# A change to a kernel

A Trainium2 kernel in raw Bass. Each change is traced through the code before it is run; then its result is given, and at the end why.

## The inputs

From the reference program:

~~~python
kernel_name = 'mk_metaformer_d1_conv_nchw512_r4_4e329b'
~~~

The reference program's inputs, by name, type and shape:

~~~text
x: float32 [4, 128, 32, 32]
L0_conv_w_scale1: float32 [32, 128, 1, 1]
L0_conv_gn1_g: float32 [32]
L0_conv_gn1_b: float32 [32]
L0_conv_w_cata: float32 [9, 32, 3, 3]
L0_conv_w_catb: float32 [9, 32, 3, 3]
L0_conv_w_catc: float32 [9, 32, 3, 3]
L0_conv_w_catd: float32 [9, 32, 3, 3]
L0_conv_w_scale2: float32 [32, 160, 1, 1]
L0_conv_gn2_g: float32 [32]
L0_conv_gn2_b: float32 [32]
L0_conv_w_scale3: float32 [128, 32, 1, 1]
L0_conv_gn3_g: float32 [128]
L0_conv_gn3_b: float32 [128]
L0_ffn_gate_w: float32 [8, 128]
L0_ffn_w1: float32 [8, 512, 128]
L0_ffn_b1: float32 [8, 512]
L0_ffn_w2: float32 [8, 128, 512]
L0_ffn_b2: float32 [8, 128]
~~~

## The kernel

This version passes the check below. Parts that the changes do not touch are left out, as marked.

~~~python
from contextlib import ExitStack
import concourse.bass as bass
import numpy as np
from concourse import mybir
from concourse.alu_op_type import AluOpType as ALU
ACT = mybir.ActivationFunctionType
F32 = mybir.dt.float32
F16 = mybir.dt.float16
I32 = mybir.dt.int32
U32 = mybir.dt.uint32
AX_X = mybir.AxisListType.X
P = 128
B, C, HH, WW = 4, 128, 32, 32
HW = HH * WW
T = B * HW
CI = 32
KK = 9
# ... lines 18 to 20 left out
WP = HH + 2 * PAD
HALF = HW // 2
RH = HH // 2
PT = HW // P
# ... lines 25 to 33 stand in the diff
SF = 2.0 ** 12
COLS = {}
def _cols():
# ... lines 37 to 51 stand in the diff
    base = COLS["ident"][0]
    def put(name, value, rows=P):
        a, b = COLS[name]
        c32[:rows, a - base:b - base] = value
    put("ident", np.eye(P))
    put("avg", 1.0 / C)
    put("group", np.kron(np.eye(C // 4), np.full((4, 4), 0.25)))
    fold = np.zeros((2, P // 2, B * KK))
    for pair in range(2):
        for w in range(2):
# ... lines 62 to 80 stand in the diff
    with ctx:
        def sb(name, shape, dt=F32):
            return ctx.enter_context(nc.sbuf_tensor(name, shape, dt))
        def sem(name):
            return ctx.enter_context(nc.semaphore(name))
        X = sb("X", [P, T])
# ... lines 87 to 93 stand in the diff
        WCB = sb("WCB", [P, KK, ND, P // 2], F16)
        W2B = sb("W2B", [P, 5, P])
        W3Z = sb("W3Z", [P, B, P])
        MV = sb("MV", [P, 4, HW])
        MSQ, VAR, LOG = MV[:, 0, :], MV[:, 1, :], MV[:, 2:4, :]
        Z = sb("Z", [P, HW])
        RX = sb("RX", [P, 2 * WP * WP])
        XD = RX[:, 0:WP * WP].rearrange("p (h w) -> p h w", w=WP)
        XP = [RX[:, (2 + i) * WP * WP // 2:(3 + i) * WP * WP // 2].bitcast(F16).rearrange("p (h w) -> p h w", w=WP)
# ... lines 103 to 105 left out
        XTL = RX[:, 0:TT * (C + E)].rearrange("p (t n) -> p t n", t=TT)
        st = sb("st", [P, 2, 6])
        aff = sb("aff", [P, 16])
        FE = sb("FE", [P, 2, PT * B * KK])
# ... lines 110 to 116 stand in the diff
        NROW = C
        XN = SCR[:, TT * C:TT * C + TT * NROW].rearrange("p (t n) -> p t n", n=NROW)
        XSQ = PR[:, 0:T // HW, :].rearrange("p a n -> p (a n)")
        Y2 = Z
        Y3_BANK = (0, 2, 6, 0)
        TOKEN_BANK = (5, 2, 3)
        OHN = 16
        OHR = SCR[:, 0:TT * C].bitcast(F16).rearrange("p (m r n) -> p m r n", r=P, n=OHN)
        OHQ = PR[:, :, :].rearrange("p a n -> p (a n)")[:, 0:3 * TT * NQ].bitcast(F16).rearrange(
            "p (m v q n) -> p m v q n", v=3, q=NQ, n=OHN)
        WIDE = RX[:, TT * (C + E):2 * WP * WP].bitcast(F16)
        IOTA_R = WIDE[:, 0:P * OHN].rearrange("p (r n) -> p r n", n=OHN)
        YIN = SCR[:, 0:2 * TT * C].rearrange("p (j t c) -> p j t c", j=2, c=C)
        CMB = PR[:, 0:2, :].rearrange("p s (i n) -> p s i n", n=C)
        OUT = PR[:, 2:4, :]
        st3 = sb("st3", [P, B, 2, 6])
        mv3 = sb("mv3", [P, 10, B])
        st4 = sb("st4", [P, TT, 6])
        ts = sb("ts", [P, 4, TT])
        gw = sb("gw", [P, 9, TT])
# ... lines 137 to 160 stand in the diff
        def prm_(name):
            a, b = COLS[name]
            return prm[:, a:b]
        def k16_(name):
            a, b = C16[name]
            return k16[:, a:b]
        def bank(i, n=512):
            return PS[:, i, 0:n]
        def banks2(i):
            return PS[:, i:i + 2, :].rearrange("p a n -> p (a n)")
# ... lines 171 to 194 left out
        oh_done, ohp_done, wide_done, gscale_done = sem("oh_done"), sem("ohp_done"), sem("wide_done"), sem("gscale_done")
# ... lines 196 to 201 left out
        tstat_done, tvar_done, tstd_done, taff_done = sem("tstat_done"), sem("tvar_done"), sem("tstd_done"), sem("taff_done")
        xn_done, rows_out = sem("xn_done"), [sem(f"rows_out{b}") for b in range(B)]
        gsub_done, gexp_done = sem("gsub_done"), sem("gexp_done")
        mask_done, rank_done = sem("mask_done"), sem("rank_done")
# ... lines 206 to 218 stand in the diff
        dve_step, pool_step = sem("dve_step"), sem("pool_step")
        out_done = [sem(f"out_done{b}") for b in range(B)]
        pool_held = sem("pool_held")
        PLAN = ('SsDssEsss', 'SsDssEsss', 'SsDssEsss', 'SPsPsDsPE')
# ... lines 223 to 241 left out
                if kind == "P":
                    ACCUMULATE.append((2 * n + 3 + h, d, n, h))
                if n % KK == KK - 1:
                    ACCUMULATE.append((2 * n + h + (14 if d < ND - 1 else 4), d, "S", h))
# ... lines 246 to 260 stand in the diff
            sp.dma_start(prm[:, :], small).then_inc(small_in, 16)
            for b in (1, 3):
                sp.dma_start(X[:, b * HW:(b + 1) * HW], x[b]).then_inc(x_in[b], 16)
            sp.dma_start(WALL[:, 0:E // 2, :], experts[:, 0:E // 2, :]).then_inc(w_in[0], 16)
            for b in range(B):
                sp.wait_ge(xn_done, PT * (b + 1))
                sp.dma_start(xr[b * HW:(b + 1) * HW, :].rearrange("(i p) n -> p i n", p=P),
                             XN[:, b * PT:(b + 1) * PT, :]).then_inc(rows_out[b], 16)
# ... lines 269 to 279 stand in the diff
                    sp.dma_start(out[b][:, h * HALF:(h + 1) * HALF],
                                 OUT[:, b % 2, h * HALF:(h + 1) * HALF]).then_inc(out_done[b], 16)
            for b in range(B):
                sp.wait_ge(out_done[b], 32)
        @block.gpsimd
        def _(pool):
# ... lines 286 to 288 left out
            for d in range(ND):
                for n in range(d * KK, (d + 1) * KK):
                    if PLAN[d][n % KK] == "s":
# ... lines 292 to 294 left out
                        nc.gpsimd.tensor_tensor(SUM2[:, d % 2, :], SUM2[:, d % 2, :], product_buffer(n),
                                                ALU.add).then_inc(ring_used, 1)
            steps = [0]
            def chain(ins):
                steps[0] += 1
                ins.then_inc(pool_step, 1)
                pool.wait_ge(pool_step, steps[0])
            def token_variance(b):
# ... lines 303 to 310 left out
                nc.gpsimd.tensor_scalar(ts[:, 1, s], ts[:, 1, s], 1.0 / C, LN_T_EPS, ALU.mult,
                                        ALU.add).then_inc(tvar_done, 1)
# ... lines 313 to 315 left out
                nc.gpsimd.tensor_tensor(nb[:, s], ts[:, 2, s], rN[:, s], ALU.mult).then_inc(taff_done, 1)
            pool.wait_ge(logit_done, ND)
            nc.gpsimd.tensor_copy(IOTA_R, k16_("iota").unsqueeze(2).to_broadcast([P, P, OHN])).then_inc(wide_done, 1)
            s = slice(HW, 2 * HW)
            pool.wait_ge(r3_done, 2)
            nc.gpsimd.tensor_tensor(X[:, s], X[:, s], R3[:, 1, :], ALU.add).then_inc(x1_done[1], 1)
# ... lines 322 to 324 left out
            nc.gpsimd.tensor_tensor(gw[:, 2, :], gw[:, 2, :], rN, ALU.mult).then_inc(gscale_done, 1)
            pool.wait_ge(gexp_done, 1)
            nc.gpsimd.tensor_scalar(gw[:, 4, :], gw[:, 3, :], 1.0, None, ALU.add).then_inc(gscale_done, 1)
            pool.wait_ge(gates_done, 1)
            nc.gpsimd.tensor_tensor(gates[:, 1, :], gw[:, 3, :], gates[:, 0, :], ALU.mult).then_inc(gates_done, 1)
            for b in range(B):
                pool.wait_ge(rows_out[b], 16)
            def gather(q):
                if q >= NR and q % 2 == 0:
                    pool.wait_ge(xt_done, (q - NR) // 2 + 1)
                    pool.sem_inc(pool_held, 1)
                nc.gpsimd.indirect_dma_start(GX[:, q % NR, :], None, xr, bass.IndirectOffsetOnAxis(
                    ap=dsti[:, 1, q:q + 1].bitcast(U32), axis=0)).then_inc(g_in[q % NR], 16)
            def scatter(q):
                if q % 2 == 0:
# ... lines 340 to 357 stand in the diff
            def inverse_std(out_, var, done):
                steps[0] += 1
                nc.scalar.activation(out_, var, ACT.Ln).then_inc(ln_done, 1)
                act.wait_ge(ln_done, steps[0])
                nc.scalar.activation(out_, out_, ACT.Exp, scale=-0.5).then_inc(done, 1)
            nc.scalar.preload_act_table_set("natural_log_exp_and_others")
            for b in (0, 2):
                act.dma_start(X[:, b * HW:(b + 1) * HW], x[b]).then_inc(x_in[b], 16)
            act.dma_start(k16[:, :], c16).then_inc(c16_in, 16)
            act.dma_start(WALL[:, E // 2:E, :], experts[:, E // 2:E, :]).then_inc(w_in[1], 16)
            for b in range(B):
                act.wait_ge(x_in[b], 16)
                nc.scalar.activation(XSQ[:, b * HW:(b + 1) * HW], X[:, b * HW:(b + 1) * HW],
                                     ACT.Square).then_inc(xsq_done, 1)
            for h in range(2):
                act.wait_ge(mean_done, h + 1)
                nc.scalar.activation(MSQ[:, h * HALF:(h + 1) * HALF], bank(h), ACT.Square).then_inc(mean2_done, 1)
# ... lines 375 to 382 left out
            nc.scalar.activation(XD[(slice(None),) + inner], plane(Z[:, :]), ACT.Relu,
                                 bias=aff[:, 5:6], scale=aff[:, 4:5]).then_inc(xd_done, 1)
            r = HI[1]
            nc.scalar.activation(XP[1][(r,) + inner], plane(Z[r, :]), ACT.Relu,
                                 bias=aff[r, 7:8], scale=aff[r, 6:7]).then_inc(xh_done, 1)
            def evacuate_logits(d):
# ... lines 389 to 391 left out
                for h in range(2):
                    nc.scalar.activation(LOG[:, d % 2, h * HALF:(h + 1) * HALF], PS[:, h, :],
                                         ACT.Copy, scale=1.0 / (SX * SW)).then_inc(log_done, 1)
            def exponential(d):
# ... lines 396 to 398 left out
                nc.scalar.activation(FHL[:, d, :, 0], FE[:, d % 2, :], ACT.Copy).then_inc(fhi_done, 1)
            def evacuate_filters(d):
                act.wait_ge(ft_done, d + 1)
                nc.scalar.activation(FT[0:8 * KK, d, :], PS[0:8 * KK, 5, :].bitcast(F16), ACT.Copy).then_inc(ftc_done, 1)
# ... lines 403 to 409 left out
            nc.scalar.activation(Y2[:, :], banks2(6), ACT.Relu, bias=aff[:, 5:6], scale=aff[:, 4:5]).then_inc(y2_done, 1)
            def relu3(images):
                part = slice(images[0], images[-1] + 1)
# ... lines 413 to 415 left out
                for b in images:
                    nc.scalar.activation(R3[:, b, :], banks2(Y3_BANK[b]), ACT.Relu,
                                         bias=mv3[:, 8, b:b + 1], scale=mv3[:, 7, b:b + 1]).then_inc(r3_done, 1)
            def evacuate_tokens(b, groups=range(PT // 2)):
                for g in (b * PT // 2 + i for i in groups):
                    act.wait_ge(tok_done, g + 1)
                    nc.scalar.activation(XTL[:, 2 * g:2 * g + 2, :].rearrange("p a n -> p (a n)"),
                                         PS[:, TOKEN_BANK[g % 3], 0:2 * (C + E)], ACT.Copy).then_inc(tokc_done, 1)
# ... lines 424 to 426 left out
            def token_norm(b, tiles=range(PT)):
                act.wait_ge(taff_done, b + 1)
                for t in (b * PT + i for i in tiles):
                    nc.scalar.activation(XN[:, t, 0:C], XTL[:, t, 0:C], ACT.Identity, bias=nb[:, t:t + 1],
                                         scale=rN[:, t:t + 1]).then_inc(xn_done, 1)
# ... lines 432 to 437 left out
            for i in range(PT // 2):
# ... lines 439 to 444 left out
            nc.scalar.activation(gw[:, 3, :], gw[:, 2, :], ACT.Exp).then_inc(gexp_done, 1)
            act.wait_ge(gscale_done, 2)
            nc.scalar.activation(gw[:, 4, :], gw[:, 4, :], ACT.Ln).then_inc(gexp_done, 1)
            act.wait_ge(gexp_done, 2)
# ... lines 449 to 477 stand in the diff
                        t = b * PT + h * PT // 2 + i
                        last = nc.scalar.activation(GY[:, (n % 2) * PT // 2 + i, :], YIN[:, 0, t, :], ACT.Copy,
                                                    scale=gates[:, 0, t:t + 1])
                    last.then_inc(gated_done, 1)
        @block.vector
        def _(dve):
            steps = [0]
            def chain(ins):
# ... lines 486 to 491 stand in the diff
            dve.wait_ge(wmean_done, 1)
            nc.vector.tensor_tensor(WC1[:, :], prm_("w1"), bank(7, CI), ALU.subtract).then_inc(wc_ready, 1)
            nc.vector.tensor_tensor(RG[:, P:P + E], prm_("gate"), PS[:, 7, CI:CI + E], ALU.subtract).then_inc(wc_ready, 1)
            chain(nc.vector.tensor_scalar(WCS[:, 0, :], prm_("wcat"), SW, None, ALU.mult))
            chain(nc.vector.scalar_tensor_tensor(WCS[:, 1, :], prm_("wcat"), SW, WCS[:, 0, :], ALU.mult, ALU.subtract))
            dve.wait_ge(zero_done, 6)
            for b in range(B):
# ... lines 499 to 503 left out
                w2 = prm_("w2").rearrange("p (s o) -> p s o", s=5)
                nc.vector.tensor_copy(W2B[rows, 0, b * CI:(b + 1) * CI], w2[rows, 0, :]).then_inc(w2b_ready, 1)
                nc.vector.tensor_scalar(W2B[rows, 1:5, b * CI:(b + 1) * CI], w2[rows, 1:5, :], 1.0 / SF, None,
                                        ALU.mult).then_inc(w2b_ready, 1)
                nc.vector.tensor_copy(W3Z[rows, b, :], prm_("w3")[rows, :]).then_inc(w3z_ready, 1)
            for h in range(2):
# ... lines 510 to 512 left out
                nc.vector.scalar_tensor_tensor(VAR[:, s], bank(4 + h), LN_C_EPS, MSQ[:, s], ALU.add,
                                               ALU.subtract).then_inc(var_done, 1)
# ... lines 515 to 522 left out
            nc.vector.tensor_scalar(aff[:, 1:2], aff[:, 1:2], GN_EPS, None, ALU.add).then_inc(gvar_done, 1)
# ... lines 524 to 527 left out
            nc.vector.tensor_scalar(aff[:, 6:8], aff[:, 4:6], SX, None, ALU.mult).then_inc(gaff_done, 1)
# ... lines 529 to 531 left out
            for i in range(2):
# ... lines 533 to 535 left out
                nc.vector.scalar_tensor_tensor(XP[i][(LO[i],) + inner], XD[r], SX, XP[i][r], ALU.mult,
                                               ALU.subtract).then_inc(xl_done, 1)
            def softmax(d, step):
# ... lines 539 to 541 left out
                if step == 0:
                    dve.wait_ge(tlog_done, d + 1)
                    nc.vector.tensor_reduce(m, tl, AX_X, ALU.max).then_inc(fmax_done, 1)
                if step == 1:
                    dve.wait_ge(fmax_done, d + 1)
                    nc.vector.tensor_tensor(fe, tl, wide, ALU.subtract).then_inc(fsub_done, 1)
                if step == 2:
                    dve.wait_ge(fexp_done, d + 1)
                    nc.vector.tensor_reduce(m, fe, AX_X, ALU.add).then_inc(fsum_done, 1)
# ... lines 551 to 553 left out
                if step == 4:
                    dve.wait_ge(frec_done, d + 1)
                    nc.vector.scalar_tensor_tensor(fe, fe, SF, wide, ALU.mult, ALU.mult).then_inc(fn_done, 1)
                if step == 5:
                    dve.wait_ge(fhi_done, d + 1)
                    nc.vector.tensor_tensor(FHL[:, d, :, 1], FE[:, d % 2, :], FHL[:, d, :, 0], ALU.subtract).then_inc(fhl_done, 1)
            for step in range(6):
                softmax(0, step)
            for n in range(NPR):
# ... lines 563 to 573 left out
                for h in range(2):
# ... lines 575 to 577 left out
                    nc.vector.tensor_tensor(plane(buffer[:, h * HALF:(h + 1) * HALF]),
                                            tap_view(XD, DILS[d], k, h * RH, RH),
                                            plane(bank(FB_BANK[(2 * n + h) % 3])), ALU.mult).then_inc(prod_done, 1)
                if kind == "E":
                    dve.wait_ge(prod_done, 2 * n + 2)
                    nc.vector.tensor_tensor(SUM1[:, d % 2, :], SUM1[:, d % 2, :], OWN, ALU.add).then_inc(own_used, 1)
# ... lines 584 to 587 left out
            nc.vector.tensor_scalar(aff[:, 1:2], aff[:, 1:2], GN_EPS, None, ALU.add).then_inc(gn2v_done, 1)
# ... lines 589 to 591 left out
            nc.vector.tensor_tensor(aff[:, 5:6], gn[:, 3:4], aff[:, 5:6], ALU.subtract).then_inc(gn2a_done, 1)
            def channel_stats(b):
                dve.wait_ge(y3_done, b + 1)
                for h in range(2):
                    last = nc.vector.bn_stats(st3[:, b, h, :], bank(Y3_BANK[b] + h))
                chain(last)
                chain(nc.vector.bn_aggr(mv3[:, 0:2, b], st3[:, b, :, :].rearrange("p a b -> p (a b)")))
            def channel_squares(a, b):
                m = mv3[:, :, a:b]
                chain(nc.vector.tensor_tensor(m[:, 2, :], m[:, 0, :], m[:, 0, :], ALU.mult))
                nc.vector.tensor_tensor(m[:, 1, :], m[:, 1, :], m[:, 2, :], ALU.add).then_inc(gs_done, b - a)
            def group_norm3(a, b):
# ... lines 604 to 607 left out
                nc.vector.scalar_tensor_tensor(m[:, 4, :], m[:, 3, :], GN_EPS, m[:, 4, :], ALU.add,
                                               ALU.subtract).then_inc(gn3v_done, b - a)
# ... lines 610 to 612 left out
                nc.vector.tensor_scalar(m[:, 8, :], m[:, 8, :], -1.0, gn[:, 5:6], ALU.mult,
                                        ALU.add).then_inc(gn3a_done, b - a)
            def residual(b):
                s = slice(b * HW, (b + 1) * HW)
                dve.wait_ge(r3_done, b + 1)
                nc.vector.tensor_tensor(X[:, s], X[:, s], R3[:, b, :], ALU.add).then_inc(x1_done[b], 1)
            def token_stats(b):
                for i in range(PT):
                    if i % 2 == 0:
                        dve.wait_ge(tokc_done, (b * PT + i) // 2 + 1)
                    last = nc.vector.bn_stats(st4[:, b * PT + i, :], XTL[:, b * PT + i, 0:C])
                last.then_inc(tstat_done, 1)
# ... lines 625 to 640 left out
            zeros, sl = g8[:, 5, :], g8[:, 0, :]
            before = flat8[:, 6 * E * TT:7 * E * TT + 1]
            def choose(a, b):
# ... lines 644 to 647 left out
                def largest(L, top, first, onehot):
# ... lines 649 to 651 left out
                    chain(nc.vector.tensor_reduce(first[:, a:b], code[:, a:b, :], AX_X, ALU.min))
                    chain(nc.vector.tensor_tensor(onehot[:, a:b, :], code[:, a:b, :], wide(first), ALU.is_equal))
                dve.wait_ge(tokc_done, b // 2)
                raw = XTL[:, a:b, C:C + E]
                largest(raw, gw[:, 1, :], gw[:, 6, :], oh1)
                chain(nc.vector.scalar_tensor_tensor(L[:, a:b, :], oh1[:, a:b, :], -1e30, raw, ALU.mult, ALU.add))
# ... lines 658 to 660 left out
            choose(0, 2 * PT)
            token_stats(2)
            choose(2 * PT, TT)
            et = "p (e t) -> p t e"
            nc.vector.tensor_tensor(mask16[:, :].rearrange(et, e=E), oh1, oh2, ALU.add).then_inc(mask_done, 1)
            nc.vector.tensor_tensor(gw[:, 2, :], gw[:, 5, :], gw[:, 1, :], ALU.subtract).then_inc(gsub_done, 1)
            token_stats(3)
            dve.wait_ge(rank_done, 1)
            dve.wait_ge(zeros_done, 2)
# ... lines 670 to 684 stand in the diff
            chain(nc.vector.tensor_copy(si[:, 0, :], slot[:, :]))
            chain(nc.vector.tensor_scalar(si[:, 1, :], si[:, 0, :], 7, None, ALU.arith_shift_right))
            nc.vector.tensor_scalar(si[:, 2, :], si[:, 0, :], P - 1, None, ALU.bitwise_and).then_inc(si_done, 1)
            nc.vector.tensor_copy(q16[:, :], si[:, 1, :]).then_inc(qr_done, 1)
# ... lines 689 to 692 left out
            for m in range(2 * TT // OHN):
                s = slice(m * OHN, (m + 1) * OHN)
                def over(v, k):
                    return v.unsqueeze(1).to_broadcast([P, k, OHN])
                nc.vector.tensor_tensor(OHQ[:, m, 2, :, :], IOTA_R[:, 0:NQ, :], over(q16[:, s], NQ),
                                        ALU.is_equal).then_inc(oh_done, 1)
                nc.vector.tensor_tensor(OHR[:, m, :, :], IOTA_R, over(r16[:, s], P), ALU.is_equal).then_inc(ohr_done, 1)
# ... lines 700 to 751 stand in the diff
                            last = nc.vector.scalar_tensor_tensor(CMB[:, b % 2, h * PT // 2 + i, :], YIN[:, 1, t, :],
                                                                  gates[:, 1, t:t + 1], GY[:, h * PT // 2 + i, :],
                                                                  ALU.mult, ALU.add)
                        last.then_inc(comb_done, 1)
                if b >= 1:
# ... lines 757 to 759 left out
                    for h in range(2):
                        dve.wait_ge(ot_done, 2 * c + h + 1)
                        nc.vector.tensor_tensor(OUT[:, c % 2, h * HALF:(h + 1) * HALF], bank(2 * (c % 2) + h),
                                                X[:, c * HW + h * HALF:c * HW + (h + 1) * HALF], ALU.add).then_inc(fin_done, 1)
        @block.tensor
        def _(pe):
            pe.wait_ge(small_in, 16)
            nc.tensor.matmul(bank(7, CI + E), prm_("avg"), prm[:, COLS["w1"][0]:COLS["gate"][1]],
                             start=True, stop=True).then_inc(wmean_done, 1)
            def per_image(first_bank, lhs, rhs, done, wait=None):
                for h in range(2):
                    for b in range(B):
                        if wait:
                            wait(b)
                        last = nc.tensor.matmul(PS[b * CI:(b + 1) * CI, first_bank + h, :], lhs,
                                                rhs[:, b * HW + h * HALF:b * HW + (h + 1) * HALF], start=True, stop=True)
                    last.then_inc(done, 1)
            per_image(0, prm_("avg")[:, 0:CI], X, mean_done, lambda b: pe.wait_ge(x_in[b], 16))
            per_image(4, prm_("avg")[:, 0:CI], XSQ, msq_done, lambda b: pe.wait_ge(xsq_done, b + 1))
# ... lines 779 to 782 left out
                    nc.tensor.matmul(bank(b), k16_("ident"), k16_("sel")[:, 0:HALF], start=True, stop=True)
            def logits(d, tap):
                if tap == 0 and d >= 1:
                    pe.wait_ge(log_done, 2 * d)
                for h in range(2):
                    for i, t in enumerate(XP):
                        if d == 0 and tap == 0 and h == 0:
                            pe.wait_ge(xl_done, i + 1)
                        last = nc.tensor.matmul(PS[i * (P // 2):(i + 1) * (P // 2), h, :], WCB[:, tap, d, :],
                                                tap_view(t, DILS[d], tap, h * RH, RH), start=(tap == 0), stop=(tap == KK - 1))
                if tap == KK - 1:
                    last.then_inc(logit_done, 1)
            def turn_logits(d, i):
# ... lines 796 to 799 left out
                last = nc.tensor.matmul(PS[:, 5, i * B * KK:(i + 1) * B * KK], LOG[:, d % 2, i * P:(i + 1) * P],
                                        prm_("fold"), start=True, stop=True)
                if i == PT - 1:
                    last.then_inc(tlog_done, 1)
            def turn_filters(d):
                pe.wait_ge(fhl_done, d + 1)
                w = 2 * B * KK
                for i in range(PT):
                    last = nc.tensor.transpose(PS[0:w, 5, i * (P // 2):(i + 1) * (P // 2)].bitcast(F16),
                                               FHL[:, d, :, :].rearrange("p a b -> p (a b)")[:, i * w:(i + 1) * w],
                                               k16_("ident"))
                last.then_inc(ft_done, 1)
            def spread(g):
# ... lines 813 to 818 left out
                nc.tensor.matmul(bank(FB_BANK[g % 3]), k16_("sel")[0:8 * KK, k * P:(k + 1) * P],
                                 FT[0:8 * KK, d, h * HALF:(h + 1) * HALF], start=True, stop=True).then_inc(fb_done, 1)
# ... lines 821 to 839 left out
            for h in range(2):
                last = nc.tensor.matmul(bank(6 + h), W2B[:, 0, :], tap_view(XD, 1, KK // 2, h * RH, RH),
                                        start=True, stop=False)
            last.then_inc(acc_done, 1)
# ... lines 844 to 849 left out
            for g in range(ACCUMULATE[-1][0] + 1):
# ... lines 851 to 855 left out
                d, at = divmod(g, 2 * KK)
# ... lines 857 to 864 left out
            def third_conv(b):
# ... lines 866 to 871 left out
                for h in range(2):
                    last = nc.tensor.matmul(bank(Y3_BANK[b] + h), W3Z[:, b, :], Y2[:, h * HALF:(h + 1) * HALF],
                                            start=True, stop=True)
                last.then_inc(y3_done, 1)
# ... lines 876 to 879 left out
            def tokens(b):
                pe.wait_ge(x1_done[b], 1)
                for g in range(b * PT // 2, (b + 1) * PT // 2):
# ... lines 883 to 886 left out
                    for i in range(2):
                        t = 2 * g + i
                        last = nc.tensor.matmul(PS[:, TOKEN_BANK[g % 3], i * (C + E):(i + 1) * (C + E)],
                                                X[:, t * P:(t + 1) * P], RG[:, :], start=True, stop=True)
                    last.then_inc(tok_done, 1)
# ... lines 892 to 902 left out
            nc.tensor.matmul(bank(0, E * TT), k16_("before"), mask16[:, :], start=True, stop=True)
            nc.tensor.matmul(bank(1, E * TT), k16_("ones"), mask16[:, :], start=True, stop=True).then_inc(rank_done, 1)
            for n in range(2 * TT):
                m = n // OHN
                if n % OHN == 0:
                    for ready in (ohp_done, ohr_done, ohq_done):
                        pe.wait_ge(ready, m + 1)
                last = nc.tensor.matmul(bank(4, 2 * NQ), OHR[:, m, :, n % OHN], OHQ[:, m, 0:2, :, n % OHN],
# ... lines 911 to 948 stand in the diff
                for h in range(2):
                    pe.wait_ge(comb_done, 2 * b + h + 1)
                    for i in range(PT // 2):
                        last = nc.tensor.transpose(PS[:, 2 * (b % 2) + h, i * P:(i + 1) * P],
                                                   CMB[:, b % 2, h * PT // 2 + i, :], prm_("ident"))
                    last.then_inc(ot_done, 1)
def kernel(**inputs):
    import concourse.bacc as _bacc
    from concourse.bass_utils import run_bass_kernel_spmd as _run
    a = {k.replace("L0_", ""): np.asarray(v) for k, v in inputs.items()}
    rep = lambda v: np.tile(v, (B, 1))
    col = lambda v, n: np.tile(v.reshape(-1, 1), (n, 1))
    wcat = np.stack([a[f"conv_w_cat{s}"].reshape(KK, CI, KK).transpose(1, 2, 0) for s in "abcd"], 2)
    c32, c16 = shape_constants()
    small = np.concatenate([
        col(a["conv_gn1_g"], B), col(a["conv_gn1_b"], B), col(a["conv_gn2_g"], B), col(a["conv_gn2_b"], B),
        col(a["conv_gn3_g"], 1), col(a["conv_gn3_b"], 1),
        a["conv_w_scale1"].reshape(CI, C).T, a["ffn_gate_w"].T,
        rep(wcat.reshape(CI, -1)),
        rep(a["conv_w_scale2"].reshape(CI, 5, CI).transpose(2, 1, 0).reshape(CI, -1)),
        rep(a["conv_w_scale3"].reshape(C, CI).T),
        c32], 1)
    arrays = {
        "x": a["x"].reshape(B, C, HW), "small": small, "c16": c16,
        "experts": np.concatenate([
# ... lines 974 to 980 stand in the diff
    aps = {k: nc.dram_tensor(k, v.shape, mybir.dt.from_np(v.dtype), kind="ExternalInput").ap() for k, v in arrays.items()}
    out = nc.dram_tensor("out", [B, C, HW], F32, kind="ExternalOutput").ap()
    build(nc, out=out, **aps)
    r = _run(nc, [arrays], core_ids=[0])
    return r.results[0]["out"].reshape(B, C, HH, WW)
~~~

## The check

Each version is built for the chip and then run in the instruction-level simulator with its race detector on. The run must end, and the outputs must be finite and agree with the reference within bounds. A version can fail by a data race, a semaphore race, a deadlock, NaN or inf, wrong values, a read of memory that it has not written, or a refusal by the build. The simulator fills memory that was never written with NaN and refuses most reads of bytes that still belong to an earlier tile.

## Change 1, to the kernel above

~~~diff
--- before.py
+++ after.py
@@ -25,9 +25,9 @@
 TT = T // P
 E, HID = 8, 512
 HC = HID // P
-PAIR = 2 * P
-NJ = (2 * T + E * (PAIR - 1)) // PAIR
-NQ = 2 * NJ
+NQ = 2 * TT
+STEP = 2 * P
+NJ = (2 * T + E * (STEP - 1)) // STEP
 LN_C_EPS, GN_EPS, LN_T_EPS = 1e-6, 1e-5, 1e-5
 SX = 2.0 ** 7
 SW = 2.0 ** 8
@@ -37,15 +37,15 @@
     at = 0
     for name, n in (("gn", 6), ("w1", CI), ("gate", E), ("wcat", KK * ND * KK), ("w2", 5 * CI),
                     ("w3", C), ("ident", P), ("avg", P), ("group", P), ("fold", 4 * KK), ("iota8", E),
-                    ("iotaq", NQ), ("row1", 1)):
+                    ("count", NJ), ("row", 1)):
         COLS[name] = (at, at + n)
         at += n
     return at
 NS = _cols()
-WX = {"w1": (0, HID), "w2": (HID, 2 * HID), "b1": (2 * HID, 2 * HID + HC), "b2": (2 * HID + HC, 2 * HID + HC + C)}
+WX = {"w1": (0, HID), "w2": (HID, 2 * HID), "b1": (2 * HID, 2 * HID + HC), "b2": (2 * HID + HC, 2 * HID + HC + 1)}
 NWX = WX["b2"][1]
 C16 = {"ident": (0, P), "before": (P, 2 * P), "ones": (2 * P, 3 * P), "iota": (3 * P, 4 * P),
-       "iotaq": (4 * P, 4 * P + NQ), "sel": (4 * P + NQ, 4 * P + NQ + KK * P)}
+       "sel": (4 * P, 4 * P + KK * P)}
 NC16 = C16["sel"][1]
 def shape_constants():
     c32 = np.zeros((P, NS - COLS["ident"][0]), np.float32)
@@ -62,19 +62,18 @@
             fold[pair, 2 * KK * w:2 * KK * (w + 1), 2 * KK * pair:2 * KK * (pair + 1)] = np.eye(2 * KK)
     put("fold", fold.reshape(P, B * KK))
     put("iota8", np.arange(E))
-    put("iotaq", np.arange(NQ))
-    put("row1", np.arange(1, P + 1)[:, None])
+    put("count", np.arange(1, NJ + 1))
+    put("row", np.arange(P)[:, None])
     c16 = np.zeros((P, NC16), np.float16)
     c16[:, 0:P] = np.eye(P)
     c16[:, P:2 * P] = np.triu(np.ones((P, P)), 1)
     c16[:, 2 * P:3 * P] = 1.0
     c16[:, 3 * P:4 * P] = np.arange(P)
-    c16[:, 4 * P:4 * P + NQ] = np.arange(NQ)
     sel = np.zeros((B, KK, 2, KK, B, CI), np.float16)
     for b in range(B):
         for k in range(KK):
             sel[b, k, :, k, b, :] = 1.0
-    c16[:B * KK * 2, 4 * P + NQ:] = sel.reshape(B * KK * 2, KK * P)
+    c16[:B * KK * 2, 4 * P:] = sel.reshape(B * KK * 2, KK * P)
     return c32, c16
 def build(nc, x, small, c16, experts, out):
     ctx = ExitStack()
@@ -87,7 +86,7 @@
         prm = sb("prm", [P, NS])
         k16 = sb("k16", [P, NC16], F16)
         WALL = sb("WALL", [P, E, NWX])
-        SCR = sb("SCR", [P, 2 * TT * C + NWX])
+        SCR = sb("SCR", [P, 2 * TT * C + STEP])
         RG = sb("RG", [P, P + E])
         WC1 = sb("WC1", [P, CI])
         WCS = sb("WCS", [P, 2, KK * ND * KK], F16)
@@ -110,7 +109,8 @@
         mx = sb("mx", [P, ND, PT * B])
         FHL = sb("FHL", [P, ND, PT * B * KK, 2], F16)
         FT = sb("FT", [P, ND, HW], F16)
-        PR = sb("PR", [P, 8, HW])
+        PRF = sb("PRF", [P, 8 * HW + STEP])
+        PR = PRF[:, 0:8 * HW].rearrange("p (a n) -> p a n", a=8)
         DIRECT = MV[:, 0:2, :]
         SUM1, SUM2, RING, OWN = PR[:, 0:2, :], PR[:, 2:4, :], PR[:, 4:7, :], PR[:, 7, :]
         R3 = PR[:, 0:4, :]
@@ -137,24 +137,26 @@
         rN, nb = gw[:, 0, :], ts[:, 3, :]
         g8 = FT[:, :, :].rearrange("p d n -> p (d n)").bitcast(F32).rearrange("p (k n) -> p k n", k=8)
         mask16 = sb("mask16", [P, E * TT], F16)
-        e8 = sb("e8", [P, 3, E])
+        e8 = sb("e8", [P, 4, E])
         e8i = sb("e8i", [P, 2, E], I32)
         si = sb("si", [P, 3, 2 * TT], I32)
         slot = sb("slot", [P, 2 * TT])
         q16, r16 = sb("q16", [P, 2 * TT], F16), sb("r16", [P, 2 * TT], F16)
-        ge = FHL[:, :, :, :].rearrange("p d g v -> p (d g v)").bitcast(F32)[:, 0:NQ * E]
-        eid = sb("eid", [P, NQ])
-        eidi = sb("eidi", [P, NQ], I32)
-        dst = sb("dst", [P, 2, NQ])
+        ge = FHL[:, :, :, :].rearrange("p d g v -> p (d g v)").bitcast(F32)[:, 0:2 * NJ * E].rearrange(
+            "p (v n) -> p v n", v=2)
+        at = sb("at", [P, 4, NJ])
+        ati = sb("ati", [P, 2, NJ], I32)
+        dst = sb("dst", [P, NQ])
         dsti = sb("dsti", [P, 3, NQ], I32)
         gates = sb("gates", [P, 2, TT])
         NR = 8
-        WE = SCR[:, TT * C:TT * C + 4 * NWX].rearrange("p (s n) -> p s n", s=4)
-        GX = PR[:, 6:8, :].rearrange("p s n -> p (s n)")[:, 0:NR * NROW].rearrange("p (r n) -> p r n", r=NR)
-        XT = MV[:, 1, :].rearrange("p (s n) -> p s n", s=4)
+        NWE = 4
+        GX = RX[:, 0:NR * C].rearrange("p (r n) -> p r n", r=NR)
+        YS = RX[:, NR * C:2 * NR * C].rearrange("p (r n) -> p r n", r=NR)
+        WE = RX[:, 2 * NR * C:2 * NR * C + NWE * NWX].rearrange("p (s n) -> p s n", s=NWE)
+        XTA, YTA = SCR, PRF
         GF = MV[:, 2:4, :]
         GY = MV[:, 0, :].rearrange("p (s n) -> p s n", n=C)
-        YS = PR[:, 5, :].rearrange("p (r n) -> p r n", r=NR)
         PS = ctx.enter_context(nc.psum_tensor("PS", [P, 8, 512], F32))
         xr = nc.dram_tensor("token_rows", [T, NROW], F32).ap()
         yr = nc.dram_tensor("expert_rows", [2 * T, C], F32).ap()
@@ -206,13 +208,13 @@
         scatter_ready = sem("scatter_ready")
         zeros_done, si_done = sem("zeros_done"), sem("si_done")
         qr_done, ohr_done, ohq_done = sem("qr_done"), sem("ohr_done"), sem("ohq_done")
-        dest_done, eid_done = sem("dest_done"), sem("eid_done")
+        dest_done, steps_done, pad_done = sem("dest_done"), sem("steps_done"), sem("pad_done")
         we_ready = sem("we_ready")
         gather_ready = sem("gather_ready")
         g_in = [sem(f"g_in{j}") for j in range(8)]
         y_out = [sem(f"y_out{j}") for j in range(8)]
         xt_done, xtc_done, h_done, gelu_done = sem("xt_done"), sem("xtc_done"), sem("h_done"), sem("gelu_done")
-        y_done, ys_done = sem("y_done"), sem("ys_done")
+        y_done, yt_done, to_done, ys_done = sem("y_done"), sem("yt_done"), sem("to_done"), sem("ys_done")
         y_in = [sem(f"y_in{i}") for i in range(2 * B)]
         comb_done, ot_done, fin_done = sem("comb_done"), sem("ot_done"), sem("fin_done")
         gates_done, gated_done = sem("gates_done"), sem("gated_done")
@@ -246,15 +248,33 @@
         ACCUMULATE.sort(key=lambda a: a[0])
         def accumulated(d, what):
             return 2 + [a[1:] for a in ACCUMULATE].index((d, what, 1))
-        TLEAD, OLAG = 2, 1
-        WLEAD = 2
-        SLAG = 8
+        NPAIR = NQ // 2
+        OLAG, WLEAD = 1, 2
+        SPILL = E - 1
+        TURN_OUT_LAG = SPILL + 2
+        AHEAD = 30
+        def turned_by(j):
+            if j < 0:
+                return 2
+            lead = 2 + min(3, j // 3) if j < 12 else max(2, 5 - (j - 8) // 4)
+            return max(turned_by(j - 1), min(NPAIR, j + 1 + lead))
         def part(j, name):
             a, b = WX[name]
-            return WE[:, j % 4, a:b]
-        def hidden_out(j, c):
-            at = (c % 2) * PAIR
-            return PS[:, 2 + 2 * (j % 2) + c // 2, at:at + PAIR]
+            return WE[:, j % NWE, a:b]
+        def first_layer(j, c):
+            at = (c % 2) * STEP
+            return PS[:, 2 + 2 * (j % 2) + c // 2, at:at + STEP]
+        IN, OUT_T = PS[:, 0, 0:STEP], PS[:, 1, 0:STEP]
+        def second_layer(j):
+            return PS[:, 6 + j % 2, 0:STEP]
+        def column(engine, j):
+            return nc.values_load(ati[0:1, 1, j:j + 1], engines=(engine,), min_val=0, max_val=2 * T - 1,
+                                  skip_runtime_bounds_check_because="a step begins at a slot of its expert")
+        def load_outputs(engine, b, h):
+            t0 = b * PT + h * PT // 2
+            engine.dma_start(YIN[:, :, t0:t0 + PT // 2, :].rearrange("p c t n -> p c (t n)"),
+                             yr.rearrange("(p c t) n -> p c (t n)", c=2, t=TT)[:, :, t0 * C:(t0 + PT // 2) * C]
+                             ).then_inc(y_in[2 * b + h], 16)
         block = ctx.enter_context(nc.Block())
         @block.sync
         def _(sp):
@@ -269,11 +289,7 @@
             for j in range(NR):
                 sp.wait_ge(y_out[j], 16 * ((NQ - 1 - j) // NR + 1))
             for b in range(B):
-                for h in range(2):
-                    t0 = b * PT + h * PT // 2
-                    for c in range(2):
-                        sp.dma_start(YIN[:, c, t0:t0 + PT // 2, :], yr[c * T + t0 * P:c * T + t0 * P + HALF, :].rearrange(
-                            "(i p) n -> p i n", p=P)).then_inc(y_in[2 * b + h], 16)
+                load_outputs(sp, b, 0)
             for b in range(B):
                 for h in range(2):
                     sp.wait_ge(fin_done, 2 * b + h + 1)
@@ -340,18 +356,17 @@
                     pool.wait_ge(ys_done, q // 2 + 1)
                     pool.sem_inc(pool_held, 1)
                 nc.gpsimd.indirect_dma_start(yr, bass.IndirectOffsetOnAxis(ap=dsti[:, 2, q:q + 1].bitcast(U32), axis=0),
-                                             YS[:, q % NR, :], None, bounds_check=2 * T - 1,
-                                             oob_is_err=False).then_inc(y_out[q % NR], 16)
+                                             YS[:, q % NR, :], None).then_inc(y_out[q % NR], 16)
             pool.wait_ge(gather_ready, 1)
             pool.sem_inc(pool_held, 1)
-            for q in range(NQ + SLAG):
+            for q in range(NQ + AHEAD):
                 if q < NQ:
                     gather(q)
-                if q == SLAG:
+                if q == AHEAD:
                     pool.wait_ge(scatter_ready, 1)
                     pool.sem_inc(pool_held, 1)
-                if q >= SLAG:
-                    scatter(q - SLAG)
+                if q >= AHEAD:
+                    scatter(q - AHEAD)
         @block.scalar
         def _(act):
             steps = [0]
@@ -449,29 +464,32 @@
             nc.scalar.activation(gates[:, 0, :], gw[:, 4, :], ACT.Exp, scale=-1.0).then_inc(gates_done, 1)
             for m in range(2 * TT // OHN):
                 act.wait_ge(oh_done, m + 1)
-                nc.scalar.activation(OHQ[:, m, 1, :, :], OHQ[:, m, 2, :, :], ACT.Copy, scale=prm_("row1")).then_inc(ohp_done, 1)
+                nc.scalar.activation(OHQ[:, m, 1, :, :], OHQ[:, m, 2, :, :], ACT.Copy, scale=prm_("row")).then_inc(ohp_done, 1)
             nc.scalar.preload_act_table_set("gelu_and_others")
-            def turned(j):
-                act.wait_ge(xt_done, j + 1)
-                nc.scalar.activation(XT[:, j % 4, :], PS[:, j % 2, 0:PAIR], ACT.Copy).then_inc(xtc_done, 1)
+            def turned(k):
+                act.wait_ge(xt_done, k + 1)
+                nc.scalar.activation(XTA[:, k * STEP:(k + 1) * STEP], IN, ACT.Copy).then_inc(xtc_done, 1)
             def gelu(j):
                 act.wait_ge(h_done, j + 1)
                 for c in range(HC):
-                    last = nc.scalar.activation(GF[:, j % 2, c * PAIR:(c + 1) * PAIR], hidden_out(j, c),
+                    last = nc.scalar.activation(GF[:, j % 2, c * STEP:(c + 1) * STEP], first_layer(j, c),
                                                 ACT.Gelu, bias=part(j, "b1")[:, c:c + 1])
                 last.then_inc(gelu_done, 1)
-            for j in range(TLEAD):
-                turned(j)
+            for k in range(turned_by(-1)):
+                turned(k)
             for j in range(NJ):
                 gelu(j)
-                if j + TLEAD < NJ:
-                    turned(j + TLEAD)
+                for k in range(turned_by(j - 1), turned_by(j)):
+                    turned(k)
             act.wait_ge(gates_done, 2)
-            act.wait_ge(y_done, NJ)
+            for j in range(NR):
+                act.wait_ge(y_out[j], 16 * ((NQ - 1 - j) // NR + 1))
+            for b in range(B):
+                load_outputs(act, b, 1)
             for b in range(B):
                 for h in range(2):
                     n = 2 * b + h
-                    act.wait_ge(y_in[n], 32)
+                    act.wait_ge(y_in[n], 16)
                     if n >= 2:
                         act.wait_ge(comb_done, n - 1)
                     for i in range(PT // 2):
@@ -486,6 +504,7 @@
                 steps[0] += 1
                 ins.then_inc(dve_step, 1)
                 dve.wait_ge(dve_step, steps[0])
+            nc.vector.memset(XTA[:, 2 * T:2 * T + STEP], 0.0).then_inc(pad_done, 1)
             dve.wait_ge(small_in, 16)
             a, g = COLS["w1"][0], COLS["gate"][0]
             nc.vector.tensor_copy(RG[:, 0:P], prm_("ident"))
@@ -670,15 +689,7 @@
             chain(nc.vector.tensor_tensor_scan(before[:, 1:], bank(1, E * TT), zeros, 0.0, ALU.add, ALU.max))
             by_e = lambda v: v.rearrange("p (e t) -> p e t", e=E)
             begin, ends = by_e(before[:, :-1])[:, :, 0], by_e(before[:, 1:])[:, :, TT - 1]
-            ntl, tend, off = (e8[:, k, :] for k in range(3))
-            chain(nc.vector.scalar_tensor_tensor(e8i[:, 0, :], ends, float(PAIR - 1), begin, ALU.add, ALU.subtract))
-            chain(nc.vector.tensor_scalar(e8i[:, 1, :], e8i[:, 0, :], 8, None, ALU.arith_shift_right))
-            chain(nc.vector.tensor_scalar(ntl, e8i[:, 1, :], 2.0, None, ALU.mult))
-            chain(nc.vector.tensor_tensor_scan(tend, ntl, ntl, 0.0, ALU.add, ALU.max))
-            chain(nc.vector.tensor_tensor(off, tend, ntl, ALU.subtract))
-            chain(nc.vector.scalar_tensor_tensor(off, off, float(P), begin, ALU.mult, ALU.subtract))
             chain(nc.vector.tensor_tensor(sl, before[:, :-1], bank(0, E * TT), ALU.add))
-            chain(nc.vector.tensor_tensor(by_e(sl), by_e(sl), off.unsqueeze(2).to_broadcast([P, E, TT]), ALU.add))
             for c, oh in enumerate((oh1, oh2)):
                 chain(nc.vector.tensor_tensor(code, oh, sl.rearrange(et, e=E), ALU.mult))
                 chain(nc.vector.tensor_reduce(slot[:, c * TT:(c + 1) * TT], code, AX_X, ALU.add))
@@ -700,52 +711,72 @@
                 dve.wait_ge(oh_done, m + 1)
                 nc.vector.tensor_tensor(OHQ[:, m, 0, :, :], OHQ[:, m, 2, :, :], over(k16_("iota")[:, s], NQ),
                                         ALU.mult).then_inc(ohq_done, 1)
-            gq = ge[:, :].rearrange("p (q e) -> p q e", e=E)
-            chain(nc.vector.tensor_tensor(gq, prm_("iotaq").unsqueeze(2).to_broadcast([P, NQ, E]),
-                                          tend.unsqueeze(1).to_broadcast([P, NQ, E]), ALU.is_ge))
-            chain(nc.vector.tensor_reduce(eid[:, :], gq, AX_X, ALU.add))
-            nc.vector.tensor_scalar(eidi[:, :], eid[:, :], float(E - 1), None, ALU.min).then_inc(eid_done, 1)
+            size, nst, tend, short = (e8[:, k, :] for k in range(4))
+            chain(nc.vector.tensor_tensor(size, ends, begin, ALU.subtract))
+            chain(nc.vector.tensor_scalar(e8i[:, 0, :], size, float(STEP - 1), None, ALU.add))
+            chain(nc.vector.tensor_scalar(e8i[:, 1, :], e8i[:, 0, :], 8, None, ALU.arith_shift_right))
+            chain(nc.vector.tensor_copy(nst, e8i[:, 1, :]))
+            chain(nc.vector.tensor_tensor_scan(tend, nst, nst, 0.0, ALU.add, ALU.max))
+            chain(nc.vector.scalar_tensor_tensor(short, nst, -float(STEP), size, ALU.mult, ALU.add))
+            step = at[:, 0, :]
+            chain(nc.vector.tensor_scalar(step, prm_("count"), tend[:, E - 1:E], -1.0, ALU.min, ALU.add))
+            past, gone = (ge[:, v, :].rearrange("p (q e) -> p q e", e=E) for v in range(2))
+            chain(nc.vector.tensor_tensor(past, step.unsqueeze(2).to_broadcast([P, NJ, E]),
+                                          tend.unsqueeze(1).to_broadcast([P, NJ, E]), ALU.is_ge))
+            chain(nc.vector.tensor_tensor(gone, past, short.unsqueeze(1).to_broadcast([P, NJ, E]), ALU.mult))
+            chain(nc.vector.tensor_reduce(at[:, 1, :], past, AX_X, ALU.add))
+            chain(nc.vector.tensor_reduce(at[:, 2, :], gone, AX_X, ALU.add))
+            nc.vector.tensor_scalar(ati[:, 0, :], at[:, 1, :], float(E - 1), None, ALU.min).then_inc(steps_done, 1)
+            nc.vector.scalar_tensor_tensor(ati[:, 1, :], step, float(STEP), at[:, 2, :], ALU.mult, ALU.add).then_inc(steps_done, 1)
             dve.wait_ge(dest_done, 1)
-            chain(nc.vector.tensor_copy(dst[:, 0, :], PS[:, 4, NQ:2 * NQ]))
-            chain(nc.vector.scalar_tensor_tensor(dst[:, 1, :], bank(4, NQ), float(P), dst[:, 0, :], ALU.mult, ALU.add))
-            chain(nc.vector.tensor_scalar(dsti[:, 0, :], dst[:, 1, :], -1.0, 0.0, ALU.add, ALU.max))
+            chain(nc.vector.tensor_copy(dst[:, :], PS[:, 4, NQ:2 * NQ]))
+            chain(nc.vector.scalar_tensor_tensor(dsti[:, 0, :], bank(4, NQ), float(P), dst[:, :], ALU.mult, ALU.add))
             nc.vector.tensor_scalar(dsti[:, 1, :], dsti[:, 0, :], T - 1, None, ALU.bitwise_and).then_inc(gather_ready, 1)
-            chain(nc.vector.tensor_scalar(dst[:, 0, :], dst[:, 1, :], 1.0, 4.0 * T, ALU.is_lt, ALU.mult))
-            nc.vector.scalar_tensor_tensor(dsti[:, 2, :], dst[:, 1, :], -1.0, dst[:, 0, :], ALU.add,
+            nc.vector.scalar_tensor_tensor(dsti[:, 2, :], dst[:, :], float(2 * TT), bank(4, NQ), ALU.mult,
                                            ALU.add).then_inc(scatter_ready, 1)
             def finish(j):
                 dve.wait_ge(y_done, j + 1)
-                s = 2 * j % NR
-                if 2 * j >= NR:
+                if j >= 1:
+                    dve.wait_ge(yt_done, j)
+                s = column(mybir.EngineType.DVE, j)
+                nc.vector.tensor_scalar(YTA[:, bass.ds(s, STEP)], second_layer(j), part(j, "b2"), None,
+                                        ALU.add).then_inc(yt_done, 1)
+            def turned_out(k):
+                s = 2 * k % NR
+                dve.wait_ge(to_done, k + 1)
+                if 2 * k >= NR:
                     for r in (s, s + 1):
-                        dve.wait_ge(y_out[r], 16 * (2 * j // NR))
-                nc.vector.tensor_tensor(YS[:, s:s + 2, :], PS[:, 6 + j % 2, 0:2 * C].rearrange("p (i n) -> p i n", i=2),
-                                        part(j, "b2").unsqueeze(1).to_broadcast([P, 2, C]), ALU.add).then_inc(ys_done, 1)
+                        dve.wait_ge(y_out[r], 16 * (2 * k // NR))
+                nc.vector.tensor_copy(YS[:, s:s + 2, :].rearrange("p r n -> p (r n)"), OUT_T).then_inc(ys_done, 1)
             def take_expert(j):
-                if j >= 4:
-                    dve.wait_ge(ys_done, j - 3)
-                e = nc.values_load(eidi[0:1, 2 * j:2 * j + 1], engines=(mybir.EngineType.DVE,), min_val=0, max_val=E - 1,
+                if j >= NWE:
+                    dve.wait_ge(yt_done, j - NWE + 1)
+                e = nc.values_load(ati[0:1, 0, j:j + 1], engines=(mybir.EngineType.DVE,), min_val=0, max_val=E - 1,
                                    skip_runtime_bounds_check_because="a minimum with E - 1 bounds it")
-                nc.vector.tensor_copy(WE[:, j % 4, :], WALL[:, bass.ds(e, 1), :].rearrange("p e n -> p (e n)")).then_inc(we_ready, 1)
+                nc.vector.tensor_copy(WE[:, j % NWE, :], WALL[:, bass.ds(e, 1), :].rearrange("p e n -> p (e n)")).then_inc(we_ready, 1)
             for w in range(2):
                 dve.wait_ge(w_in[w], 16)
-            dve.wait_ge(eid_done, 1)
+            dve.wait_ge(steps_done, 2)
             for b in range(B):
                 dve.wait_ge(rows_out[b], 16)
             for j in range(WLEAD):
                 take_expert(j)
             for j in range(NJ + OLAG):
+                if j >= OLAG:
+                    finish(j - OLAG)
+                if 0 <= j - TURN_OUT_LAG < NPAIR:
+                    turned_out(j - TURN_OUT_LAG)
                 if j + WLEAD < NJ:
                     take_expert(j + WLEAD)
-                if j >= OLAG:
-                    finish(j - OLAG)
+            for k in range(NJ + OLAG - TURN_OUT_LAG, NPAIR):
+                turned_out(k)
             dve.wait_ge(gates_done, 2)
             for b in range(B + 1):
                 if b < B:
                     if b >= 2:
                         dve.wait_ge(ot_done, 2 * (b - 1))
                     for h in range(2):
-                        dve.wait_ge(y_in[2 * b + h], 32)
+                        dve.wait_ge(y_in[2 * b + h], 16)
                         dve.wait_ge(gated_done, 2 * b + h + 1)
                         for i in range(PT // 2):
                             t = b * PT + h * PT // 2 + i
@@ -911,38 +942,54 @@
                                         start=(n == 0), stop=(n == 2 * TT - 1))
             last.then_inc(dest_done, 1)
             keep_busy(16, 7)
-            def turn(j):
+            def turn_in(k):
+                if k >= 1:
+                    pe.wait_ge(xtc_done, k)
                 for i in range(2):
-                    q = 2 * j + i
+                    q = 2 * k + i
                     pe.wait_ge(g_in[q % NR], 16 * (q // NR + 1))
-                    last = nc.tensor.transpose(PS[:, j % 2, i * P:(i + 1) * P], GX[:, q % NR, :], prm_("ident"))
+                    last = nc.tensor.transpose(IN[:, i * P:(i + 1) * P], GX[:, q % NR, :], prm_("ident"))
                 last.then_inc(xt_done, 1)
             def hidden(j):
                 pe.wait_ge(we_ready, j + 1)
-                pe.wait_ge(xtc_done, j + 1)
+                pe.wait_ge(xtc_done, min(j + 1, NPAIR))
+                s = column(mybir.EngineType.PE, j)
                 for c in range(HC):
-                    last = nc.tensor.matmul(hidden_out(j, c), part(j, "w1")[:, c * P:(c + 1) * P],
-                                            XT[:, j % 4, :], start=True, stop=True)
+                    last = nc.tensor.matmul(first_layer(j, c), part(j, "w1")[:, c * P:(c + 1) * P],
+                                            XTA[:, bass.ds(s, STEP)], start=True, stop=True)
                 last.then_inc(h_done, 1)
             def output(j):
                 pe.wait_ge(gelu_done, j + 1)
                 if j >= 2:
-                    pe.wait_ge(ys_done, j - 1)
+                    pe.wait_ge(yt_done, j - 1)
+                for c in range(HC):
+                    last = nc.tensor.matmul(second_layer(j), part(j, "w2")[:, c * C:(c + 1) * C],
+                                            GF[:, j % 2, c * STEP:(c + 1) * STEP], start=(c == 0), stop=(c == HC - 1))
+                last.then_inc(y_done, 1)
+            def turn_out(k):
+                pe.wait_ge(yt_done, min(k + SPILL + 1, NJ))
+                if k >= 1:
+                    pe.wait_ge(ys_done, k)
                 for i in range(2):
-                    for c in range(HC):
-                        a = c * PAIR + i * P
-                        last = nc.tensor.matmul(PS[:, 6 + j % 2, i * C:(i + 1) * C], GF[:, j % 2, a:a + P],
-                                                part(j, "w2")[:, c * C:(c + 1) * C], start=(c == 0), stop=(c == HC - 1))
-                last.then_inc(y_done, 1)
-            for j in range(TLEAD):
-                turn(j)
+                    q = 2 * k + i
+                    last = nc.tensor.transpose(OUT_T[:, i * P:(i + 1) * P], YTA[:, q * P:(q + 1) * P], prm_("ident"))
+                last.then_inc(to_done, 1)
+            pe.wait_ge(pad_done, 1)
+            pe.wait_ge(steps_done, 2)
+            for k in range(turned_by(-1)):
+                turn_in(k)
             for j in range(NJ + OLAG):
                 if j < NJ:
                     hidden(j)
-                if j + TLEAD < NJ:
-                    turn(j + TLEAD)
                 if j >= OLAG:
                     output(j - OLAG)
+                if 0 <= j - TURN_OUT_LAG < NPAIR:
+                    turn_out(j - TURN_OUT_LAG)
+                if j < NJ:
+                    for k in range(turned_by(j - 1), turned_by(j)):
+                        turn_in(k)
+            for k in range(NJ + OLAG - TURN_OUT_LAG, NPAIR):
+                turn_out(k)
             for b in range(B):
                 if b >= 2:
                     pe.wait_ge(fin_done, 2 * (b - 1))
@@ -974,7 +1021,7 @@
             a["ffn_w1"].transpose(2, 0, 1),
             a["ffn_w2"].reshape(E, C, HC, P).transpose(3, 0, 2, 1).reshape(P, E, HID),
             a["ffn_b1"].reshape(E, HC, P).transpose(2, 0, 1),
-            np.tile(a["ffn_b2"].reshape(1, E, C), (P, 1, 1))], 2),
+            a["ffn_b2"].T.reshape(C, E, 1)], 2),
     }
     arrays = {k: np.ascontiguousarray(v) for k, v in arrays.items()}
     nc = _bacc.Bacc("TRN2", target_bir_lowering=False, num_devices=1)
~~~

### Trace

1. The hunks in order.
- Constants: `NQ = 2*TT` = 64 (was 78), `STEP` = 256, `NJ` = (8192+2040)//256 = 39, `NPAIR` = 32.
- Constant columns: `count`, `row` replace `iotaq`, `row1`; `b2` is one column, so `NWX` = 1029.
- `SCR` is 8192+256 wide; `PRF` is 8192+256 wide, `PR` a view of it.
- `at`, `ati` replace `eid`, `eidi`; `dst`, `ge` reshaped; `GX`, `YS`, `WE` move into `RX`; `XTA` = `SCR`, `YTA` = `PRF`.
- New semaphores `steps_done`, `pad_done`, `yt_done`, `to_done`.
- Helpers `turned_by`, `column`, `load_outputs`; `IN` is bank 0, `OUT_T` bank 1.
- SP loads h=0 outputs only. Pool: `AHEAD` = 30, the scatter's `bounds_check` and `oob_is_err` arguments dropped.
- ScalarE: `turned` writes `XTA`, `gelu` uses `first_layer`, h=1 loads move here.
- VectorE: pad memset, unpadded slots, step table, `finish`, `turned_out`, `take_expert`.
- TensorE: `turn_in`, `hidden` with register column, swapped `output`, `turn_out`.
- Host: `b2` transposed to [C, E, 1].

2. `turned_by`: (-1)=2; j=0: lead 2, 3; j=1: 4; j=2: 5; j=3: lead 3, 7; j=9: lead 5, 15; j=11: 17; j=12: lead 4, 17; j=20: lead 2, 23; j=29: 32. TensorE issues `turn_in(0)`, `turn_in(1)`, `hidden(0)`, `turn_in(2)`, `hidden(1)`, `output(0)`, `turn_in(3)`, and so on. ScalarE issues `turned(0)`, `turned(1)`, `gelu(0)`, `turned(2)`, `gelu(1)`.

3. Is the moving operand of `hidden(j)` written before it is read? The writer is `turned(k)`: `activation(XTA[:, k*STEP:(k+1)*STEP], IN, Copy).then_inc(xtc_done, 1)`, so `xtc_done` = n covers pairs 0..n-1, columns 0..256n-1. The reader takes `XTA[:, bass.ds(s, STEP)]` after `pe.wait_ge(xtc_done, min(j + 1, NPAIR))`.
- The column is s = step*256 + sum of `short` over past experts, with `short` = size - 256*nst between -255 and 0. So s ≤ 256j and s+256 ≤ 256(j+1).
- j=0: s=0, columns 0..255, pair 0, needs 1; the wait is 1.
- j=10 with, say, sum short = -300: s=2260, columns 2260..2515, inside pairs 8 and 9; the wait is 11.
- j=38: the wait is 32, all 8192 columns. s ≤ 8191, so the read ends at 8446 < 8448, in the pad.
The bound s+256 ≤ 256(j+1) shows that j+1 is sufficient. Whether the detector resolves the register value or takes the whole range is not printed.

4. The pad: `memset(XTA[:, 8192:8448], 0.0).then_inc(pad_done, 1)`, and `pe.wait_ge(pad_done, 1)` precedes the loop. `XN` covers `SCR` 4096..8191, `OHR` 0..4095, `YIN` 0..8191, so no printed user overwrites 8192 onward.

5. Does `turned` overwrite live `SCR` data? Pairs 0..15 land on `OHR`. Its matmuls end in `dest_done`, which leads through `gather_ready`, `g_in` and `xt_done` to `turned`. Pairs 16..31 land on `XN`; Pool runs `pool.wait_ge(rows_out[b], 16)` before any gather. Both chains order the write.

6. `RX` reuse. `GX` is 0..1023, `YS` 1024..2047, `WE` 2048..6163. `XTL` alone spans 32*136 = 4352 columns and `WIDE` follows; `PAD` is in left-out lines, so the width of `RX` cannot be formed and the fit is not tested. With `IOTA_R` at 4352..5375, `WE` slots 2 and 3 (4106..6163) overlap it. `take_expert(2)` comes on VectorE after the `IOTA_R` readers and after several `chain` waits on later VectorE instructions. `GX` over `XTL` is written after `gather_ready`, after `rows_out` (token_norm done) and after the VectorE chains past `token_stats(3)`. `bn_stats` signals `tstat_done`, which feeds `taff_done`, `xn_done` and `rows_out`, so that read is ordered too.

7. Banks. `IN`: `turn_in(k)` waits `xtc_done ≥ k`, so `turned(k-1)` has left bank 0. `turn_in(0)` follows the VectorE read of bank 0 through `gather_ready`. `OUT_T`: `turn_out(k)` waits `ys_done ≥ k`. `first_layer(j)` on banks 2/3 or 4/5: `hidden(j)` follows `output(j-2)`, which waited `gelu_done ≥ j-1`, covering `gelu(j-2)`. `hidden(1)` writes bank 4, last read by `dsti[:, 2, :]` with `scatter_ready`; `we_ready ≥ 2` comes from a later VectorE instruction, and the Trainium skill, page "PSUM — Partial Sum Buffer", gives that queue only as strict FIFO. `finish` and the earlier `take_expert` stood in this same position, and `dve.wait_ge(steps_done, 2)` does not cover it. A remaining risk, not shown to fail. `second_layer(j)`: `output(j)` waits `yt_done ≥ j-1`, covering `finish(j-2)`.

8. `GF` slot reuse: `gelu(j)` waits `h_done ≥ j+1`; `hidden(j)` is issued after `output(j-2)`, and matmuls complete in program order by that page. `WE` slot: `take_expert(j)` waits `yt_done ≥ j-3`, i.e. `finish(j-4)`, which waited `y_done ≥ j-3` and so follows `gelu`, `hidden` and `output` of j-4.

9. `YTA`. `finish(j)` writes s..s+255, spilling into the next expert's columns; `dve.wait_ge(yt_done, j)` orders the overwrite by later steps. Which steps touch pair k? Step j with e experts past has s ≥ 256j - 255e, e ≤ 7, so s < 256(k+1) gives j ≤ k+7. `turn_out(k)` waits `yt_done ≥ min(k+8, 39)`, finishes 0..k+7. Step k+8 has s ≥ 256(k+8) - 1785 = 256k+263, beyond pair k. Steps beyond the total repeat the last real step with equal values; for them j is at least the real step count. Could s fall in pair 30? `turn_out(31)` waits for all 39. `turn_out(30)` waits 38, while `finish(38)` may repeat a last step. That needs the total below 39 and s < 7936; the last step reaches column 8191, so s ≥ 7936 when the last expert is nonempty. All 8192 columns get written, since every token takes two experts. `OHQ` in `PR` is dead after `dest_done`.

10. Indices. With dense slots every (q, r) receives one entry: bank 4 column q holds n = c*32+t, column 64+q holds p. The gather row (128n+p) & 4095 = 128t+p matches `xr`. The scatter row 64p+n matches `"(p c t) n"` and stays ≤ 8191. The product `iota[:, s]` needs n ≤ 63, within 128. `output` now gives [C, tokens], `b2` a per-partition scalar, consistent with the host layout. Float-to-int writes into `e8i`, `ati`, `dsti` hold exact integers.

11. Cycle check on Pool. `scatter(0)` follows `gather(30)`, which waits `xt_done ≥ 12`: `turn_in(11)`, issued at j ≤ 7 (turned_by(6)=11, (7)=12). `scatter(0)` waits `ys_done ≥ 1`: `turn_out(0)` at j=9. Before it TensorE needs turns up to turned_by(8)=13, gathers to 25, available. At j=9+k, `turn_out(k)` needs gathers below 2*turned_by(8+k), and `turned_out(k)` needs scatters to 2k-7. Pool issues gathers to 2m+30 before needing `ys_done ≥ m+1`. With ys=k, gathers to 2k+30 exist once `xt_done ≥ k+12`; turned_by(8+k) ≥ k+12 is required before `scatter(2k)`, else later. k=0: 13. For `turned_out(4)`, scatters 0 and 1 follow `gather(30)`, needing `xt_done ≥ 12`: met. `turned_out(k)` needs `gather(2k+23)`, `xt_done ≥ k+8`; turned_by(8+k) ≥ min(32, k+11) meets it. Turns needed: k=1, 15 pairs, gathers to 29 ≤ 32. No cycle appears.

12. `YIN` loads over `XTA` wait all `y_out` (128 each), which follow `turned_out(31)`, `yt_done` = 39 and every `hidden`. One DMA per `y_in`, so 16 matches. `GY`, `CMB` follow through `y_in`.

13. Weighing. No certain fault is traced. The riskiest new access is the register-addressed read in `hidden`, closed by `pe.wait_ge(xtc_done, min(j + 1, NPAIR))` given s ≤ 256j. Possible faults are the detector's handling of dynamic slices, a build refusal of a register-offset TensorE operand, and SBUF growth. The forecast is a pass.

Verdict before the run: it passes the check (chance of passing: 62 in 100).

### Result

The version passed the check. It also gave the right result on a Trainium2 chip.

## Why change 1 passed

A near version failed with a data race:

~~~text
RaceCondition: Single-core race (core 0)
WRITE(PRF) without proper synchronization with prior op WRITE(PRF) which is DVE instruction #289, but this WRITE is only synchronized with DVE instructions through #288.
Prior Instruction I-1931 : DVE TensorScalarPtr out=[dt.float32@PRF_set:R[DVE_tmp_1929][[8448, 128], [1, 256]]] in=[dt.float32@PS_set+3072:[[4096, 128], [1, 256]], dt.float32@RX_set+3076:[[6272, 128], [1, 1]]] op0=AluOpType.add reverse0=False op1=AluOpType.bypass reverse1=False apply_transpose=False is_tensor_scalar_addr=False is_scalar_tensor_tensor=False is_tensor_tensor_scan=False negate_second_output=False  update:S[yt_done]++1
[cut]
~~~

From that version to this one:

~~~diff
--- before.py
+++ after.py
@@ -737,4 +737,6 @@
             def finish(j):
                 dve.wait_ge(y_done, j + 1)
+                if j >= 1:
+                    dve.wait_ge(yt_done, j)
                 s = column(mybir.EngineType.DVE, j)
                 nc.vector.tensor_scalar(YTA[:, bass.ds(s, STEP)], second_layer(j), part(j, "b2"), None,
~~~

The most exposed place is `finish(j)`, which writes 256 columns of `YTA` (`PRF`) from a register-held column. When an expert's last step is short, it spills into the next expert's columns. The next step overwrites the spill and must land last. `dve.wait_ge(yt_done, j)` holds `finish(j)` until `finish(j-1)` has completed.

The near version lacks that wait. Its prior instruction writes `PRF` through a register and reads `PS_set+3072` (6·512, bank 6) and `RX_set+3076` (2048+1028, `b2` of `WE` slot 0). That is `finish(j)` with j a multiple of 4. The second writer is cut from the message; it is likely `finish(j+1)`.

That instruction waits only on `y_done ≥ j+2`. `output(j+1)` follows `hidden(j+2)`, whose `we_ready ≥ j+3` comes from `take_expert(j+2)`, the VectorE instruction just before `finish(j)`. The wait in `take_expert(j+3)`, `yt_done ≥ j`, reaches only `finish(j-1)`. This likely explains "through #288" against #289.

The rule comes from the message: two writes on VectorE that the detector takes to overlap need a wait or an explicit drain between them, and queue order does not count. The Trainium skill, page "VectorE: DVE Perf Modes", measures stale data for a same-engine read-after-write and does not cover write-after-write. Harm on a chip from the near version is not run.

The trace in hindsight. One comparison, in step 7, does not hold; Step 9 decided it by naming the spill and `dve.wait_ge(yt_done, j)`; step 13 ranked the read in `hidden` as riskier than that write.

Step 6 rested on the left-out `PAD`. The message prints an `RX` row of 6272, and `WE` ends at 6163, so it fits.

Step 7 left bank 4 open and leaned on the earlier code. That comparison fails: before the change the last read of bank 4 was `dst[:, 1, :]`, inside a `chain`, and the `scatter_ready` instruction read only `dst`, so the unchained read of bank 4 is new. The message counts ordering "through" a VectorE instruction, so `we_ready ≥ 2` from `take_expert(1)` likely covers the earlier `dsti[:, 2, :]` read for the detector.

The pass settles step 13's doubts: the register-offset TensorE operand builds, SBUF suffices, and the detector accepts the dynamic slices. Whether it resolves the register value stays open.

To carry over. When a change makes successive instructions of one engine write fixed-width slices at register-held offsets, work out whether the slices can overlap. If they can, on VectorE find a wait or an explicit drain that covers the earlier write.
